# A change to a kernel

A Trainium2 kernel in raw Bass. Each change is traced through the code before it is run; then its result is given, and at the end why.

## The inputs

From the reference program:

~~~python
kernel_name = 'mk_gnn_resnorm_d4_gnn_r16_6c43f1'
~~~

The reference program's inputs, by name, type and shape:

~~~text
x: float32 [6250, 64]
src: int32 [200000]
dst: int32 [200000]
edge_attr_16: float32 [200000, 16]
edge_attr_8: float32 [200000, 8]
edge_weight: float32 [200000]
edge_weight1: float32 [200000, 1]
L0_gnn_w1: float32 [2, 64, 64]
L0_gnn_root1: float32 [64, 64]
L0_gnn_b1: float32 [64]
L0_gnn_w2: float32 [2, 64, 64]
L0_gnn_root2: float32 [64, 64]
L0_gnn_b2: float32 [64]
L1_gnn_weight: float32 [256, 64]
L1_gnn_bias: float32 [64]
L1_gnn_trans_weight: float32 [8, 64]
L1_gnn_attention_weight: float32 [64, 1]
L1_gnn_edge_attention_weight: float32 [64, 1]
L1_gnn_agg_weights: float32 [3]
L2_gnn_w1: float32 [64, 16]
L2_gnn_b1: float32 [16]
L2_gnn_w2: float32 [16, 32]
L2_gnn_b2: float32 [32]
L2_gnn_w3: float32 [32, 64]
L2_gnn_b3: float32 [64]
L2_gnn_lw: float32 [128, 64]
L2_gnn_lb: float32 [64]
L3_gnn_Wn: float32 [64, 64]
L3_gnn_We: float32 [16, 64]
L3_gnn_att_src: float32 [64]
L3_gnn_att_dst: float32 [64]
L3_gnn_att_edge: float32 [64]
~~~

## The kernel

This version passes the check below. Parts that the changes do not touch are left out, as marked.

~~~python
from contextlib import ExitStack
import numpy as np
import concourse.bass as bass
from concourse import mybir
from concourse.alu_op_type import AluOpType as ALU
F32 = mybir.dt.float32
BF16 = mybir.dt.bfloat16
I32 = mybir.dt.int32
ACT = mybir.ActivationFunctionType
AX = mybir.AxisListType
P = 128
N = 6250
C = 64
E = 200000
J = -(-N // P)
# ... lines 16 to 18 left out
EP = P * T
# ... lines 20 to 30 left out
RUN = C + LABELS + 2 * C
SLICE = 16
GROUP_SLOTS = 7
PICKS = 4
class Chain:
    def __init__(self, eng, sem, base=0):
        self.eng, self.sem, self.n = eng, sem, base
# ... lines 38 to 41 left out
class Signal:
    def __init__(self, sem):
        self.sem, self.base = sem, 0
def flat(ap):
    return ap.rearrange("p a b -> p (a b)")
def offsets(ap):
    return bass.IndirectOffsetOnAxis(ap=ap, axis=0)
def dense(nc, sig, xs, weights, out, width, store=None, bias=None, block=None, scope=None, prepare=None, ready=0):
    G = GROUP_SLOTS
    GROUPS = J // G
    with ExitStack() as ctx:
        ctx = scope or ctx
# ... lines 54 to 56 left out
        def sb(name, shape):
            return [ctx.enter_context(nc.sbuf_tensor(f"{name}{uid}_{b}", shape, F32)) for b in range(2)]
# ... lines 59 to 64 left out
        block = block or ctx.enter_context(nc.Block())
        dve_s = sig["dve_step"]
        dve_base, prepared = dve_s.base, [0]
        copied, turned, turned_sb, product, saved, moved = (sig[n] for n in ("copied", "turned", "turned_sb", "product", "saved", "moved"))
        def each_group(eng, body):
            with eng.Fori(0, GROUPS // 2) as j:
                body(2 * j, 0)
                body(2 * j + 1, 1)
            body(GROUPS - 1, 0)
        @block.vector
        def _(dve):
# ... lines 76 to 81 left out
            def add_bias(i, b):
# ... lines 83 to 86 left out
                nc.vector.tensor_tensor(out[:, bass.ds(i * G, G), 0:width], acc[b % ACCS][:, 0:G, 0:width], rows, ALU.add).then_inc(saved.sem, 1)
            if prepare:
                step = Chain(dve, dve_s.sem, dve_base)
                for i in range(GROUPS):
                    prepare(dve, step, i, slice(i * G, (i + 1) * G))
                    prepared[0] = (step.n - dve_base) // (i + 1)
                    copy_out(i, i % 2)
                    if i:
                        add_bias(i - 1, (i - 1) % 2)
                add_bias(GROUPS - 1, 0)
                dve_s.base = step.n
                return
            copy_out(0, 0)
            with dve.Fori(0, GROUPS // 2) as j:
                for b in range(2):
                    copy_out(2 * j + b + 1, 1 - b)
                    add_bias(2 * j + b, b)
            add_bias(GROUPS - 1, 0)
        @block.scalar
        def _(act):
            if ready:
                act.wait_ge(dve_s.sem, ready)
            def copy(i, b):
                act.wait_ge(turned.sem, turned.base + i - 1)
                if prepare:
                    act.wait_ge(dve_s.sem, dve_base + prepared[0] * (i + 1))
                for k in range(K):
                    ins = nc.scalar.activation(xin[k][b][:], xs[k][:, bass.ds(i * G, G), :], ACT.Copy)
                ins.then_inc(copied.sem, 1)
            def save(i, b):
                if bias is not None:
                    return
# ... lines 119 to 125 stand in the diff
            with act.Fori(0, GROUPS // 2 - 1) as j:
                for b in range(2):
                    copy(2 * j + b + 2, b)
                    save(2 * j + b, b)
            copy(GROUPS - 1, 0)
# ... lines 131 to 134 left out
        def _(pe):
            def turn(i, b):
                pe.wait_ge(copied.sem, copied.base + i + 1)
                pe.wait_ge(turned_sb.sem, turned_sb.base + i)
                pe.sem_inc(sig["rounds"].sem, 1)
                for k in range(K):
                    for g in range(G):
                        ins = nc.tensor.transpose(tp[k][0:k_dims[k], g, :], xin[k][b][:, g, :], sig["ident"][:])
                ins.then_inc(turned.sem, 1)
            def multiply(i, b):
                pe.wait_ge(turned_sb.sem, turned_sb.base + i + 1)
                pe.wait_ge(saved.sem, saved.base + i + 1 - ACCS)
                for g in range(G):
# ... lines 148 to 156 stand in the diff
                    turn(2 * j + b + 1, 1 - b)
                    multiply(2 * j + b, b)
            multiply(GROUPS - 1, 0)
        if store is not None:
            @block.sync
            def _(sp):
                def send(i, b):
                    sp.wait_ge(saved.sem, saved.base + i + 1)
                    sp.dma_start(store[:, bass.ds(i * G, G), :], out[:, bass.ds(i * G, G), 0:store.shape[2]]).then_inc(moved.sem, 16)
                each_group(sp, send)
                sp.wait_ge(moved.sem, moved.base + 16 * GROUPS)
            moved.base += 16 * GROUPS
        for s in (copied, turned, turned_sb, product, saved):
            s.base += GROUPS
def complete_and_fetch(nc, sig, carries, final, n_sum, width, fix_at, running, ends, agg, beside=None, groups=None):
    link, step_pen, use_pen = carries
    n_max = width - n_sum
    with ExitStack() as ctx:
        uid = nc.next_id()
        fixed = ctx.enter_context(nc.sbuf_tensor(f"fixed{uid}", [P, width], F32))
# ... lines 177 to 180 left out
        block = ctx.enter_context(nc.Block())
        fetched, pe_s, dve_s = sig["fetched"], sig["pe_step"], sig["dve_step"]
        @block.gpsimd
        def _(pool):
            pool.indirect_dma_start(out=fixed[:], out_offset=None, in_=running, in_offset=offsets(fix_at[:])).then_inc(fetched.sem, 16)
            pool.wait_ge(dve_s.sem, dve_s.base + (5 if n_max else 1))
            pool.indirect_dma_start(out=running, out_offset=offsets(fix_at[:]), in_=fixed[:], in_offset=None).then_inc(fetched.sem, 16)
            pool.wait_ge(fetched.sem, fetched.base + 32)
            for j in range(J):
                pool.indirect_dma_start(out=agg[:, j, :], out_offset=None, in_=running, in_offset=offsets(ends[:, j:j + 1])).then_inc(
                    groups[j // GROUP_SLOTS] if groups else fetched.sem, 16)
            if groups:
                for group in groups:
                    pool.wait_ge(group, 16 * GROUP_SLOTS)
            else:
                pool.wait_ge(fetched.sem, fetched.base + 32 + 16 * J)
        @block.tensor
        def _(pe):
            nc.tensor.matmul(ps[:, 0:n_sum], link[:], final[:, 0:n_sum], start=True, stop=True).then_inc(pe_s.sem, 1)
            if n_max:
                nc.tensor.transpose(pt[0:n_max, 0:P], final[:, n_sum:width], sig["ident"][:]).then_inc(pe_s.sem, 1)
                pe.wait_ge(dve_s.sem, dve_s.base + 4)
                nc.tensor.transpose(pt[:, P:P + n_max], run[0:n_max, 0:P], sig["ident"][0:n_max, 0:n_max]).then_inc(pe_s.sem, 1)
        @block.vector
        def _(dve):
            step = Chain(dve, dve_s.sem, dve_s.base)
            if n_max:
# ... lines 208 to 213 left out
                dve.wait_ge(fetched.sem, fetched.base + 16)
                nc.vector.tensor_tensor(fixed[:, n_sum:width], fixed[:, n_sum:width], pt[:, P:P + n_max], ALU.max)
            dve.wait_ge(pe_s.sem, pe_s.base + 1)
            dve.wait_ge(fetched.sem, fetched.base + 16)
            step(nc.vector.tensor_tensor(fixed[:, 0:n_sum], fixed[:, 0:n_sum], ps[:, 0:n_sum], ALU.add))
        fetched.base += 32 + (0 if groups else 16 * J)
        pe_s.base += 3 if n_max else 1
        dve_s.base += 5 if n_max else 1
        if beside:
            beside(block, ctx)
def spread(ap, n):
    return ap.unsqueeze(2).broadcast_to([ap.shape[0], ap.shape[1], n])
def repeat(ap, n):
    return ap.unsqueeze(1).broadcast_to([ap.shape[0], n, ap.shape[1]])
def carry_masks(nc, sig, first, last, link, step_pen, use_pen, block=None, scope=None, ready=None):
    with ExitStack() as ctx:
        uid = nc.next_id()
        ctx = scope or ctx
# ... lines 232 to 234 left out
        block = block or ctx.enter_context(nc.Block())
        pe_s, dve_s = sig["pe_step"], sig["dve_step"]
# ... lines 237 to 247 left out
            step(nc.vector.tensor_scalar(diag[:], sig["ident"][:], first, None, ALU.mult))
# ... lines 249 to 257 left out
def node_ranges(nc, sig, cnt, begin, end_row, begin_row, block=None, scope=None):
    with ExitStack() as ctx:
        uid = nc.next_id()
        ctx = scope or ctx
        upto = ctx.enter_context(nc.sbuf_tensor(f"upto{uid}", [P, J], F32))
        has = ctx.enter_context(nc.sbuf_tensor(f"has{uid}", [P, J], F32))
        tmp = ctx.enter_context(nc.sbuf_tensor(f"rtmp{uid}", [P, J], F32))
        ps = ctx.enter_context(nc.psum_tensor(f"pbefore{uid}", [P, 512], F32))
        block = block or ctx.enter_context(nc.Block())
        pe_s, dve_s = sig["pe_step"], sig["dve_step"]
# ... lines 268 to 272 left out
        def _(dve):
# ... lines 274 to 277 left out
            step(nc.vector.tensor_tensor(begin[:], upto[:], cnt[:], ALU.subtract))
            step(nc.vector.tensor_scalar(has[:], cnt[:], 0.0, None, ALU.is_gt))
            for ahead, rows, offset in ((upto, end_row, -1.0), (begin, begin_row, 0.0)):
                if rows is not None:
                    step(nc.vector.scalar_tensor_tensor(tmp[:], ahead[:], offset - EP, has[:], ALU.add, ALU.mult))
# ... lines 283 to 315 stand in the diff
    per = 2 + B + 2 * count + 4 * rank
    with ExitStack() as ctx:
        uid = nc.next_id()
        def sb(name, shape, dt=F32):
            return ctx.enter_context(nc.sbuf_tensor(f"{name}{uid}", shape, dt))
        def pair(name, shape, dt=F32):
            return [sb(f"{name}{h}_", shape, dt) for h in range(2)]
        def sem(name):
            return ctx.enter_context(nc.semaphore(f"{name}{uid}"))
# ... lines 325 to 352 left out
        block = ctx.enter_context(nc.Block())
# ... lines 354 to 357 left out
        def _(sp):
            for h, cut in enumerate((slice(0, C // 2), slice(C // 2, width))):
                sp.dma_start(running[EP:EP + 1, cut], zeros[0:1, cut]).then_inc(stored[h], 16)
# ... lines 361 to 369 left out
        def _(pool):
            with pool.Fori(0, IT) as i:
                for h in range(2):
                    pool.wait_ge(indexed[h], i + 1)
                    pool.sem_inc(sig["rounds"].sem, 1)
                    for k in range(B):
                        pool.indirect_dma_start(out=rows[h][:, k, :], out_offset=None, in_=table,
                                                in_offset=offsets(index[h][:, k:k + 1])).then_inc(gathered[h], 16)
        @block.scalar
        def _(act):
# ... lines 380 to 390 left out
            def stage_index(h, at):
                nc.scalar.copy(index[h][:], edge["src"][:, bass.ds(at, B)]).then_inc(indexed[h], 1)
            def ranks(i, h):
                n = (2 * i + h) * Q
                turn_out(n, 0)
                for q in range(Q):
                    act.wait_ge(same, n + q + 1)
                    nc.scalar.activation(flat(earlier[q % 2][:]), flat(p_same[:, 0:PAIRS, :]), ACT.Relu).then_inc(same_sb, 1)
# ... lines 399 to 402 left out
            def turn_out(n, q):
                act.wait_ge(turned, n + 1)
                nc.scalar.activation(flat(lo_t[q % 2][:]), flat(p_turn[:, 0:GROUP, :]), ACT.Copy)
                nc.scalar.activation(flat(lo_tf[q % 2][:]), flat(p_turn[:, 0:GROUP, :]), ACT.Copy).then_inc(turned_sb, 1)
# ... lines 407 to 423 left out
        if count or rank:
            @block.tensor
            def _(pe):
# ... lines 427 to 432 left out
                def turn(n, h, q):
                    pe.wait_ge(turned_sb, n + 1)
                    for k in range(GROUP):
                        ins = nc.tensor.transpose(p_turn[:, k, :], one_lo[h][:, q * GROUP + k, :], sig["ident_b"][:])
                    ins.then_inc(turned, 1)
# ... lines 438 to 453 left out
                        nc.tensor.matmul(p_seen[:, 0:J], sig["ident"][:], seen[q % 2][:], start=True, stop=False)
# ... lines 455 to 476 left out
        def _(dve):
# ... lines 478 to 495 left out
                    def step(ins):
                        ins.then_inc(stepped, 1)
                        n[0] += 1
                    def after():
                        dve.wait_ge(stepped, INIT + per * (2 * i + h) + n[0])
# ... lines 501 to 523 left out
            nc.vector.tensor_copy(final[:, 0:width], run[1][:, B - 1, :]).then_inc(stepped, 1)
def store_and_split(nc, sig, make, rows, width, table, parts):
    with ExitStack() as ctx:
        rest = ctx.enter_context(nc.sbuf_tensor(f"rest{nc.next_id()}", [P, J, width], F32))
        block = ctx.enter_context(nc.Block())
        on_vector(nc, sig, make, block)
        def body(step):
            left = rows
            for k, part in enumerate(parts):
                for c in range(width // SLICE):
                    cut = slice(c * SLICE, (c + 1) * SLICE)
# ... lines 535 to 540 left out
def graph_pass(nc, sig, table, width, edge, parts, running, final, zeros):
# ... lines 542 to 550 left out
    with ExitStack() as ctx:
        uid = nc.next_id()
        def sb(name, shape, dt=F32):
            return ctx.enter_context(nc.sbuf_tensor(f"{name}{uid}", shape, dt))
        def pair(name, shape, dt=F32):
            return [sb(f"{name}{h}_", shape, dt) for h in range(2)]
        def sem(name):
            return ctx.enter_context(nc.semaphore(f"{name}{uid}"))
# ... lines 559 to 571 left out
        block = ctx.enter_context(nc.Block())
        running_v = running[0:EP, :].rearrange("(p t) c -> p t c", p=P)
        @block.sync
        def _(sp):
            for h in range(2):
                cut = slice(h * width // 2, (h + 1) * width // 2)
                sp.dma_start(running[EP:EP + 1, cut], zeros[0:1, cut]).then_inc(stored[h], 16)
# ... lines 579 to 585 left out
        def _(pool):
            with pool.Fori(0, IT) as i:
                for h in range(2):
                    pool.wait_ge(indexed[h], i + 1)
                    pool.sem_inc(sig["rounds"].sem, 1)
                    for k in range(GATHERED):
                        pool.indirect_dma_start(out=rows[h][:, ON_CHIP + k, :], out_offset=None, in_=table,
                                                in_offset=offsets(index[h][:, k:k + 1])).then_inc(gathered[h], 16)
# ... lines 594 to 618 left out
            def turn(n, h):
                pe.wait_ge(stepped, INIT + per * n - AFTER_HOT)
                pe.sem_inc(sig["rounds"].sem, 1)
                for k in range(ON_CHIP):
                    ins = nc.tensor.transpose(p_turn[:, k, :], one_lo[h][:, k, :], sig["ident_b"][:])
                ins.then_inc(turned, 1)
# ... lines 625 to 650 left out
                    def step(ins):
                        ins.then_inc(stepped, 1)
                        n[0] += 1
                    def after(back=0):
                        dve.wait_ge(stepped, INIT + per * (2 * i + h) + n[0] - back)
# ... lines 656 to 689 left out
def spread_to_edges(nc, sig, block, node_rows, begin_row, edge_rows, table, first_key, first_rows, saved=0):
    with ExitStack() as ctx:
        fetched, moved = sig["fetched"], sig["moved"]
# ... lines 693 to 696 left out
                    pool.wait_ge(sig["saved"].sem, saved + j // 7 + 1)
# ... lines 698 to 703 left out
def attention_pass(nc, sig, table, edge, labels, label_rows, node_rows, first_rows, w_label, w_label_att, running, final, sent, zeros):
# ... lines 705 to 707 left out
    with ExitStack() as ctx:
        def sb(name, shape, dt=F32):
            return ctx.enter_context(nc.sbuf_tensor(name, shape, dt))
# ... lines 711 to 719 left out
        product = sb("a_product", [P, B, C])
# ... lines 721 to 728 left out
        block = ctx.enter_context(nc.Block())
# ... lines 730 to 815 left out
        def _(dve):
# ... lines 817 to 822 left out
                    def step(ins):
                        ins.then_inc(stepped, 1)
                        n[0] += 1
                    def after(back=0):
                        dve.wait_ge(stepped, INIT + per * (2 * i + h) + n[0] - back)
# ... lines 828 to 871 left out
            nc.vector.tensor_copy(final[:], run[1][:, B - 1, :]).then_inc(stepped, 1)
def source_pass(nc, sig, block, ctx, sent, w_labels, running, final, zeros):
    SUMS = C + LABELS
    PRODUCTS = B * C // 512
    per = 4 + 2 * B
    def sb(name, shape, dt=F32):
        return ctx.enter_context(nc.sbuf_tensor(name, shape, dt))
    def pair(name, shape, dt=F32):
        return [sb(f"{name}{h}", shape, dt) for h in range(2)]
    def sem(name):
        return ctx.enter_context(nc.semaphore(name))
# ... lines 883 to 897 left out
    def _(sp):
# ... lines 899 to 907 left out
        for h in range(2):
            cut = slice(h * RUN // 2, (h + 1) * RUN // 2)
            sp.dma_start(running[EP:EP + 1, cut], zeros[0:1, cut]).then_inc(stored[h], 16)
# ... lines 911 to 918 left out
    def _(act):
        act.sem_inc(turned, 1)
        with act.Fori(0, IT) as i:
            for h in range(2):
# ... lines 923 to 930 left out
                for m in range(PRODUCTS):
                    act.wait_ge(projected, PRODUCTS * n + m + 1)
                    cut = slice(m * B // PRODUCTS, (m + 1) * B // PRODUCTS)
                    nc.scalar.activation(peak[h][:, cut, C:2 * C], p_ef[:, cut, :], ACT.Copy).then_inc(peaked, 1)
    @block.tensor
    def _(pe):
        pe.sem_inc(peaked, PRODUCTS)
        with pe.Fori(0, IT) as i:
            for h in range(2):
# ... lines 940 to 943 left out
                nc.tensor.transpose(p_turn[:, 0:P], flat(label[:]), sig["ident"][:]).then_inc(turned, 1)
                pe.wait_ge(turned_sb, n + 1)
                for m in range(PRODUCTS):
                    cut = slice(m * B // PRODUCTS, (m + 1) * B // PRODUCTS)
                    nc.tensor.matmul(flat(p_ef[:, cut, :]), label_t[:], flat(w_labels[:, cut, :]), start=True, stop=True).then_inc(projected, 1)
    @block.vector
    def _(dve):
# ... lines 951 to 956 left out
                def step(ins):
                    ins.then_inc(stepped, 1)
                    n[0] += 1
                def after(back=0):
                    dve.wait_ge(stepped, INIT + per * (2 * i + h) + n[0] - back)
# ... lines 962 to 981 left out
        nc.vector.tensor_copy(final[:, 0:RUN], run[1][:, B - 1, :]).then_inc(stepped, 1)
def softmax_pass(nc, sig, table, edge, attrs, w_edge, w_edge_att, running, final, zeros):
    per = 13 + B + 1
    S, W = C + 1, C + 2
    with ExitStack() as ctx:
        def sb(name, shape, dt=F32):
            return ctx.enter_context(nc.sbuf_tensor(name, shape, dt))
        def pair(name, shape, dt=F32):
            return [sb(f"{name}{h}", shape, dt) for h in range(2)]
        def sem(name):
            return ctx.enter_context(nc.semaphore(name))
# ... lines 993 to 1006 left out
        block = ctx.enter_context(nc.Block())
# ... lines 1008 to 1010 left out
        def _(sp):
# ... lines 1012 to 1016 left out
            sp.dma_start(running[EP:EP + 1, :], zeros[0:1, 0:W]).then_inc(stored[0], 16)
# ... lines 1018 to 1028 left out
        def _(pool):
            with pool.Fori(0, IT) as i:
                for h in range(2):
                    pool.wait_ge(staged[h], i + 1)
                    pool.sem_inc(sig["rounds"].sem, 1)
                    for k in range(B):
                        pool.indirect_dma_start(out=rows[h][:, k, :], out_offset=None, in_=table,
                                                in_offset=offsets(index[h][:, k:k + 1])).then_inc(gathered[h], 16)
        @block.scalar
        def _(act):
            def stage(h, at):
                nc.scalar.activation(keep[h][:], edge["keep"][:, bass.ds(at, B)], ACT.Copy)
                nc.scalar.activation(at_dst[h][:], edge["at_dst"][:, bass.ds(at, B)], ACT.Copy)
                nc.scalar.copy(index[h][:], edge["src"][:, bass.ds(at, B)]).then_inc(staged[h], 1)
# ... lines 1043 to 1067 left out
        def _(dve):
            nc.vector.memset(run[1][:, B - 1, :], 0.0).then_inc(stepped, 1)
            nc.vector.memset(top[1][:, B:B + 1], -BIG).then_inc(stepped, INIT - 1)
            with dve.Fori(0, IT) as i:
                for h in range(2):
                    n = [0]
                    def step(ins):
                        ins.then_inc(stepped, 1)
                        n[0] += 1
                    def after(back=0):
                        dve.wait_ge(stepped, INIT + per * (2 * i + h) + n[0] - back)
# ... lines 1079 to 1107 left out
                        step(nc.vector.scalar_tensor_tensor(run[h][:, k, 0:S], before, factor[h][:, B + k:B + k + 1], msg[h][:, k, :], ALU.mult, ALU.add))
                    step(nc.vector.tensor_copy(run[h][:, :, S], top[h][:, 1:1 + B]))
# ... lines 1110 to 1116 stand in the diff
            return ctx.enter_context(nc.sbuf_tensor(name, shape, F32))
        fixed, diag, tops, weight_t, weight = sb("m_fixed", [P, W]), sb("m_diag", [P, P]), sb("m_tops", [P, P]), sb("m_weight_t", [P, P]), sb("m_weight", [P, P])
# ... lines 1119 to 1121 left out
        block = ctx.enter_context(nc.Block())
        fetched, pe_s, act_s, dve_s = sig["fetched"], sig["pe_step"], sig["act_step"], sig["dve_step"]
        @block.gpsimd
        def _(pool):
            pool.indirect_dma_start(out=fixed[:], out_offset=None, in_=running, in_offset=offsets(fix_at[:])).then_inc(fetched.sem, 16)
            pool.wait_ge(dve_s.sem, dve_s.base + 8)
# ... lines 1128 to 1135 stand in the diff
            pe.wait_ge(dve_s.sem, dve_s.base + 1)
            nc.tensor.matmul(ps[:, 0:P], sig["ones"][:], diag[:], start=True, stop=True).then_inc(pe_s.sem, 1)
            pe.wait_ge(act_s.sem, act_s.base + 1)
            nc.tensor.transpose(pt[:, P:2 * P], weight_t[:], sig["ident"][:]).then_inc(pe_s.sem, 1)
            pe.wait_ge(dve_s.sem, dve_s.base + 7)
            nc.tensor.matmul(ps[:, P:P + S], weight[:], final[:, 0:S], start=True, stop=True).then_inc(pe_s.sem, 1)
        @block.scalar
        def _(act):
            act.wait_ge(dve_s.sem, dve_s.base + 6)
            nc.scalar.activation(weight_t[:], tops[:], ACT.Exp, bias=neg[:]).then_inc(act_s.sem, 1)
            nc.scalar.activation(scale[:], fixed[:, S:W], ACT.Exp, bias=neg[:]).then_inc(act_s.sem, 1)
        @block.vector
        def _(dve):
            step = Chain(dve, dve_s.sem, dve_s.base)
            step(nc.vector.tensor_scalar(diag[:], sig["ident"][:], final[:, S:W], None, ALU.mult))
# ... lines 1151 to 1154 left out
            dve.wait_ge(fetched.sem, fetched.base + 16)
            step(nc.vector.tensor_tensor(top[:], top[:], fixed[:, S:W], ALU.max))
            step(nc.vector.tensor_scalar(neg[:], top[:], -1.0, None, ALU.mult))
            dve.wait_ge(pe_s.sem, pe_s.base + 3)
            step(nc.vector.tensor_copy(weight[:], pt[:, P:2 * P]))
# ... lines 1160 to 1169 stand in the diff
        @block.vector
        def _(dve):
            step = Chain(dve, sig["dve_step"].sem, sig["dve_step"].base)
            body(step)
            sig["dve_step"].base = step.n
def on_groups(nc, sig, prepare, block):
    @block.vector
    def _(dve):
        step = Chain(dve, sig["dve_step"].sem, sig["dve_step"].base)
        for g in range(J // GROUP_SLOTS):
            prepare(dve, step, g, slice(g * GROUP_SLOTS, (g + 1) * GROUP_SLOTS))
        sig["dve_step"].base = step.n
def moves(nc, sig, copies, block=None, after=0):
    with ExitStack() as ctx:
        block = block or ctx.enter_context(nc.Block())
# ... lines 1185 to 1188 left out
                sp.wait_ge(sig["dve_step"].sem, after)
# ... lines 1190 to 1193 left out
def gnn(nc, out, x, src, dst, u, ew, labels, label_rows, attrs, spline1, root1, bias01, spline2, root2, bias02,
        w_att, bias1, trans, trans_t, att, edge_att, agg_weights, gw1, gb1, gw2, gb2, gw3, gb3, lw, lb,
        wn, wn_t, we, we_t, att_src, att_dst, att_edge, stop=None):
    V = nc.vector
    with ExitStack() as ctx:
        def dram(name, shape):
            return nc.dram_tensor(name, shape, F32, kind="Internal").ap()
        def sb(name, shape, dt=F32, scope=ctx):
            return scope.enter_context(nc.sbuf_tensor(name, shape, dt))
        sig = {n: Signal(ctx.enter_context(nc.semaphore(n))) for n in
               ("copied", "turned", "turned_sb", "product", "saved", "fetched", "pe_step", "act_step", "dve_step", "pool_step", "moved", "rounds")}
        spline_table = dram("spline_table", [NP, 2 * C])
        att_table = dram("att_table", [NP, 2 * C + 1])
        gcn_table = [dram(f"gcn_table{k}", [NP, c]) for k, c in enumerate((16, 16, 32))]
        soft_table = dram("soft_table", [NP, C + 2])
        range_table = dram("range_table", [NP, 1])
        running = {w: dram(f"running{w}", [EP + 1, w]) for w in (C + 1, C, 16, 32, C + 2)}
# ... lines 1211 to 1232 left out
        first_dst, first_dst_f, last_dst_f, fix_dst = sb("first_dst", [P, 1], I32), sb("first_dst_f", [P, 1]), sb("last_dst_f", [P, 1]), sb("fix_dst", [P, 1], I32)
        link, step_pen, use_pen = sb("link", [P, P]), sb("step_pen", [P, P]), sb("use_pen", [P, P])
        xs = sb("xs", [P, J, C])
        y = sb("y", [P, J, C])
        final = sb("final", [P, 4 * C])
        cnt_dst, cnt_src, begin_dst, begin_src = (sb(n, [P, J]) for n in ("cnt_dst", "cnt_src", "begin_dst", "begin_src"))
        end_dst, first_at, end_src = (sb(n, [P, J], I32) for n in ("end_dst", "first_at", "end_src"))
        r_dst, r_src, ew_sum, dinv = (sb(n, [P, J]) for n in ("r_dst", "r_src", "ew_sum", "dinv"))
# ... lines 1241 to 1247 left out
        lws = [sb(f"lws{k}", [C, C]) for k in range(2)]
# ... lines 1249 to 1262 left out
        w0 = [sb(f"w0_{k}", [C, 3 * C], F32, l0) for k in range(2)]
        b0 = [sb(f"b0_{k}", [P, C], F32, l0) for k in range(2)]
# ... lines 1265 to 1340 left out
        carries = (link, step_pen, use_pen)
        with ExitStack() as tmp:
            d, own = sb("d", [P, J, 2 * C], F32, tmp), sb("own", [P, J, C], F32, tmp)
            h = sb("h0", [P, J, C], F32, tmp)
            dense(nc, sig, [xs], [w0[0][:, 0:2 * C]], d, 2 * C, nodes(spline_table))
            for k in range(2):
                node_rows, to = (xs, h) if k == 0 else (h, y)
                width = C + 1 if k == 0 else C
# ... lines 1349 to 1351 left out
                spline_pass(nc, sig, spline_table, width, edge, running[width], final, zeros,
                            cleared=() if k == 0 else (steps(begun_x), steps(begun_s)))
                with ExitStack() as fetch:
                    if k == 0:
                        node_ranges(nc, sig, cnt_dst, begin_dst, end_dst, first_at)
                    agg_k = sb(f"agg0_{k}", [P, J, width], F32, fetch)
                    groups = [fetch.enter_context(nc.semaphore(f"fetched0_{k}_{g}")) for g in range(J // GROUP_SLOTS)]
                    def mean_and_own(dve, step, g, cut):
                        dve.wait_ge(groups[g], 16 * GROUP_SLOTS)
                        step(V.tensor_tensor(to[:, cut, :], agg_k[:, cut, 0:C], spread(r_dst[:, cut], C), ALU.mult))
                        step(V.tensor_tensor(to[:, cut, :], to[:, cut, :], own[:, cut, :], ALU.add))
                    def inverse_degree(step):
# ... lines 1364 to 1380 stand in the diff
                            (out[LAST * J:N, :].unsqueeze(0), xs[LAST:LAST + 1, 0:REST, :])])
        if stop == 0:
            return finish()
        with ExitStack() as tmp:
# ... lines 1385 to 1387 left out
            with ExitStack() as rows:
                t1 = sb("t1", [P, J, 2 * C + 1], F32, rows)
                with ExitStack() as c2:
                    ps = c2.enter_context(nc.psum_tensor("p_label_att", [P, 512], F32))
                    block = c2.enter_context(nc.Block())
                    act_s, pe_s, dve_s = sig["act_step"], sig["pe_step"], sig["dve_step"]
                    TABLE, SHIFTED, DEGREES = dve_s.base + 4, dve_s.base + 6, dve_s.base + 9
                    @block.scalar
                    def _(act):
                        act.wait_ge(dve_s.sem, SHIFTED)
                        nc.scalar.activation(mix[:], mix[:], ACT.Exp).then_inc(act_s.sem, 1)
                        act.wait_ge(dve_s.sem, DEGREES)
                        nc.scalar.activation(dinv[:], ew_sum[:], ACT.Sqrt).then_inc(act_s.sem, 1)
# ... lines 1401 to 1406 left out
                    def _(dve):
# ... lines 1408 to 1425 left out
                        dve.wait_ge(act_s.sem, act_s.base + 1)
# ... lines 1427 to 1432 stand in the diff
                        dve_s.base = step.n
                    act_s.base += 2
# ... lines 1435 to 1449 left out
            ends = sb("ends", [P, 4], F32, tmp)
# ... lines 1451 to 1461 left out
            with nc.Block() as block:
                fetched, dve_s = sig["fetched"], sig["dve_step"]
                @block.gpsimd
                def _(pool):
                    pool.wait_ge(dve_s.sem, dve_s.base + 1)
                    pool.indirect_dma_start(out=end_first[:], out_offset=None, in_=range_table, in_offset=offsets(first_src[:])).then_inc(fetched.sem, 16)
                @block.vector
                def _(dve):
# ... lines 1470 to 1472 left out
                    dve.wait_ge(fetched.sem, fetched.base + 16)
                    step(V.tensor_tensor(fix_src[:], end_first[:], chunk_end[:], ALU.min))
                    dve_s.base = step.n
                fetched.base += 16
            comb_dst, comb_lab = sb("comb_dst", [P, J, 2 * C], F32, tmp), sb("comb_lab", [P, J, 2 * LABELS], F32, tmp)
            with ExitStack() as rows:
                agg_src = sb("agg_src", [P, J, RUN], F32, rows)
# ... lines 1480 to 1491 stand in the diff
            widths = (16, 16, 32)
            t = [sb(f"gt{k}", [P, J, c], F32, tmp) for k, c in enumerate(widths)]
            agg = [sb(f"gagg{k}", [P, J, c], F32, tmp) for k, c in enumerate(widths)]
            x2, x3, x4 = sb("x2", [P, J, 16], F32, tmp), sb("x3", [P, J, 32], F32, tmp), sb("x4", [P, J, C], F32, tmp)
            def convolve(k, make, beside):
                c = widths[k]
                with ExitStack() as split:
                    parts = [sb(f"part{k}_{n}", [P, c // SLICE, J, SLICE], BF16, split) for n in range(3)]
                    store_and_split(nc, sig, make, t[k], c, nodes(gcn_table[k]), parts)
                    edge = {"src": src_i, "src_lo": src_lo, "src_hi": src_hi, "keep": keep, "weight": ew_s}
                    graph_pass(nc, sig, gcn_table[k], c, edge, parts, running[c], final, zeros)
                with ExitStack() as fetch:
                    groups = [fetch.enter_context(nc.semaphore(f"fetched2_{k}_{g}")) for g in range(J // GROUP_SLOTS)]
                    def own_part(dve, step, g, cut):
                        dve.wait_ge(groups[g], 16 * GROUP_SLOTS)
                        step(V.tensor_tensor(agg[k][:, cut, :], agg[k][:, cut, :], t[k][:, cut, :], ALU.add))
                        step(V.tensor_tensor(agg[k][:, cut, :], agg[k][:, cut, :], spread(dinv[:, cut], c), ALU.mult))
                    complete_and_fetch(nc, sig, carries, final, c, c, fix_dst, running[c], end_dst, agg[k],
                                       beside=lambda block, scope: beside(block, scope, own_part), groups=groups)
            def relu(step, h):
                step(V.tensor_scalar(flat(h[:]), flat(h[:]), 0.0, None, ALU.max))
            def scaled(step, to, h, c):
                step(V.tensor_tensor(to[:], h[:], spread(dinv[:], c), ALU.mult))
            def second_table(step):
                step(V.tensor_tensor(agg[0][:], agg[0][:], repeat(gb[0][:], J), ALU.add))
                relu(step, agg[0])
# ... lines 1518 to 1521 left out
            def after_third(block, scope, own_part):
                dense(nc, sig, [xs], [lws[0][:]], y, C, bias=lbs[:], block=block, scope=scope)
                dense(nc, sig, [agg[2]], [w3[:]], x4, C, bias=gb[2][:], block=block, scope=scope, prepare=own_part)
            dense(nc, sig, [xs], [w1[:]], x2, 16)
            convolve(0, lambda step: scaled(step, t[0], x2, 16), lambda block, _, own_part: on_groups(nc, sig, own_part, block))
            convolve(1, second_table, lambda block, scope, own_part: dense(nc, sig, [agg[1]], [w2[:]], x3, 32, bias=gb[1][:], block=block, scope=scope, prepare=own_part))
# ... lines 1528 to 1534 stand in the diff
            t3 = sb("t3", [P, J, C + 2], F32, tmp)
            first_rows = sb("first_rows3", [P, C + 2], F32, tmp)
            at_dst, begun = sb("at_dst", [P, T + B], F32, tmp), sb("begun3", [P, T], F32, tmp)
            with ExitStack() as c2:
# ... lines 1539 to 1553 left out
            with ExitStack() as scope:
                block = scope.enter_context(nc.Block())
                saved = sig["saved"].base
# ... lines 1557 to 1560 left out
                step(V.memset(at_dst[:, T:T + B], 0.0))
                step(V.tensor_tensor_scan(at_dst[:, 0:T], keep[:, 0:T], begun[:], first_rows[:, C + 1:C + 2], ALU.mult, ALU.add))
# ... lines 1563 to 1576 stand in the diff
    from concourse.bass_utils import run_bass_kernel_spmd
    def chunks(name, fill):
# ... lines 1579 to 1612 left out
~~~

## The check

Each version is built for the chip and then run in the instruction-level simulator with its race detector on. The run must end, and the outputs must be finite and agree with the reference within bounds. A version can fail by a data race, a semaphore race, a deadlock, NaN or inf, wrong values, a read of memory that it has not written, or a refusal by the build. The simulator fills memory that was never written with NaN and refuses most reads of bytes that still belong to an earlier tile.

## Change 1, to the kernel above

~~~diff
--- before.py
+++ after.py
@@ -119,7 +119,12 @@
                 act.wait_ge(product.sem, product.base + i + 1)
                 nc.scalar.activation(out[:, bass.ds(i * G, G), 0:width], acc[b % ACCS][:, 0:G, 0:width], ACT.Copy).then_inc(saved.sem, 1)
             if prepare:
-                each_group(act, lambda i, b: (copy(i, b), save(i, b)))
+                copy(0, 0)
+                with act.Fori(0, GROUPS // 2) as j:
+                    for b in range(2):
+                        copy(2 * j + b + 1, 1 - b)
+                        save(2 * j + b, b)
+                save(GROUPS - 1, 0)
                 return
             copy(0, 0)
             copy(1, 1)
@@ -148,9 +153,6 @@
                     for k in range(K):
                         ins = nc.tensor.matmul(acc[b % ACCS][:, g, 0:width], xt[k][b][:, g, :], weights[k], start=(k == 0), stop=(k == K - 1))
                 ins.then_inc(product.sem, 1)
-            if prepare:
-                each_group(pe, lambda i, b: (turn(i, b), multiply(i, b)))
-                return
             turn(0, 0)
             with pe.Fori(0, GROUPS // 2) as j:
                 for b in range(2):
@@ -283,33 +285,40 @@
                     step(nc.vector.tensor_scalar(rows[:], tmp[:], float(EP), None, ALU.add))
         pe_s.base += 1
         dve_s.base += 4 + 2 * ((end_row is not None) + (begin_row is not None))
-def layer_norm(nc, sig, x, y, out):
+def layer_norm(nc, sig, y, out, block=None, scope=None, prepare=None):
     with ExitStack() as ctx:
         uid = nc.next_id()
+        ctx = scope or ctx
         s = ctx.enter_context(nc.sbuf_tensor(f"lnsum{uid}", [P, J], F32))
         sq = ctx.enter_context(nc.sbuf_tensor(f"lnsq{uid}", [P, J, C], F32))
         std = ctx.enter_context(nc.sbuf_tensor(f"lnstd{uid}", [P, J], F32))
-        block = ctx.enter_context(nc.Block())
+        block = block or ctx.enter_context(nc.Block())
         act_s, dve_s = sig["act_step"], sig["dve_step"]
+        cuts = [slice(g, g + GROUP_SLOTS) for g in range(0, J, GROUP_SLOTS)] if prepare else [slice(0, J)]
+        variances = []
         @block.vector
         def _(dve):
             step = Chain(dve, dve_s.sem, dve_s.base)
-            step(nc.vector.tensor_tensor(flat(y[:]), flat(x[:]), flat(y[:]), ALU.add))
-            step(nc.vector.tensor_reduce(s[:], y[:], AX.X, ALU.add))
-            step(nc.vector.tensor_scalar(s[:], s[:], 1.0 / C, None, ALU.mult))
-            step(nc.vector.tensor_tensor(y[:], y[:], spread(s[:], C), ALU.subtract))
-            step(nc.vector.tensor_tensor(flat(sq[:]), flat(y[:]), flat(y[:]), ALU.mult))
-            step(nc.vector.tensor_reduce(s[:], sq[:], AX.X, ALU.add))
-            step(nc.vector.tensor_scalar(s[:], s[:], 1.0 / C, 1e-5, ALU.mult, ALU.add))
-            dve.wait_ge(act_s.sem, act_s.base + 1)
-            step(nc.vector.reciprocal(s[:], std[:]))
-            step(nc.vector.tensor_tensor(out[:], y[:], spread(s[:], C), ALU.mult))
+            for g, cut in enumerate(cuts):
+                if prepare:
+                    prepare(dve, step, g, cut)
+                step(nc.vector.tensor_reduce(s[:, cut], y[:, cut, :], AX.X, ALU.add))
+                step(nc.vector.tensor_scalar(s[:, cut], s[:, cut], 1.0 / C, None, ALU.mult))
+                step(nc.vector.tensor_tensor(y[:, cut, :], y[:, cut, :], spread(s[:, cut], C), ALU.subtract))
+                step(nc.vector.tensor_tensor(sq[:, cut, :], y[:, cut, :], y[:, cut, :], ALU.mult))
+                step(nc.vector.tensor_reduce(s[:, cut], sq[:, cut, :], AX.X, ALU.add))
+                step(nc.vector.tensor_scalar(s[:, cut], s[:, cut], 1.0 / C, 1e-5, ALU.mult, ALU.add))
+                variances.append(step.n)
+                dve.wait_ge(act_s.sem, act_s.base + g + 1)
+                step(nc.vector.reciprocal(s[:, cut], std[:, cut]))
+                step(nc.vector.tensor_tensor(out[:, cut, :], y[:, cut, :], spread(s[:, cut], C), ALU.mult))
+            dve_s.base = step.n
         @block.scalar
         def _(act):
-            act.wait_ge(dve_s.sem, dve_s.base + 7)
-            nc.scalar.activation(std[:], s[:], ACT.Sqrt).then_inc(act_s.sem, 1)
-        act_s.base += 1
-        dve_s.base += 9
+            for cut, made in zip(cuts, variances):
+                act.wait_ge(dve_s.sem, made)
+                nc.scalar.activation(std[:, cut], s[:, cut], ACT.Sqrt).then_inc(act_s.sem, 1)
+        act_s.base += len(cuts)
 def spline_pass(nc, sig, table, width, edge, running, final, zeros, cleared=()):
     count, ranked, extra = "count" in edge, edge.get("ranked"), "extra" in edge
     rank = ranked is not None
@@ -1110,7 +1119,7 @@
                     assert n[0] == per, n
             dve.wait_ge(stepped, INIT + per * 2 * IT)
             nc.vector.tensor_copy(final[:], run[1][:, B - 1, :]).then_inc(stepped, 1)
-def complete_softmax(nc, sig, link, final, fix_at, running, ends, agg):
+def complete_softmax(nc, sig, link, final, fix_at, running, ends, agg, groups, beside):
     S, W = C + 1, C + 2
     with ExitStack() as ctx:
         def sb(name, shape):
@@ -1128,8 +1137,9 @@
             pool.indirect_dma_start(out=running, out_offset=offsets(fix_at[:]), in_=fixed[:], in_offset=None).then_inc(fetched.sem, 16)
             pool.wait_ge(fetched.sem, fetched.base + 32)
             for j in range(J):
-                pool.indirect_dma_start(out=agg[:, j, :], out_offset=None, in_=running, in_offset=offsets(ends[:, j:j + 1])).then_inc(fetched.sem, 16)
-            pool.wait_ge(fetched.sem, fetched.base + 32 + 16 * J)
+                pool.indirect_dma_start(out=agg[:, j, :], out_offset=None, in_=running, in_offset=offsets(ends[:, j:j + 1])).then_inc(groups[j // GROUP_SLOTS], 16)
+            for group in groups:
+                pool.wait_ge(group, 16 * GROUP_SLOTS)
         @block.tensor
         def _(pe):
             nc.tensor.transpose(pt[:, 0:P], link[:], sig["ident"][:]).then_inc(pe_s.sem, 1)
@@ -1160,10 +1170,11 @@
             dve.wait_ge(pe_s.sem, pe_s.base + 4)
             dve.wait_ge(act_s.sem, act_s.base + 2)
             step(nc.vector.scalar_tensor_tensor(fixed[:, 0:S], fixed[:, 0:S], scale[:], ps[:, P:P + S], ALU.mult, ALU.add))
-        fetched.base += 32 + 16 * J
+        fetched.base += 32
         pe_s.base += 4
         act_s.base += 2
         dve_s.base += 8
+        beside(block, ctx)
 def on_vector(nc, sig, body, block=None):
     with ExitStack() as ctx:
         block = block or ctx.enter_context(nc.Block())
@@ -1364,17 +1375,19 @@
                         step(V.tensor_scalar(r_dst[:], cnt_dst[:], 1.0, None, ALU.max))
                         step(V.reciprocal(r_dst[:], r_dst[:]))
                     def beside(block, scope):
-                        dense(nc, sig, [node_rows], [w0[k][:, 2 * C:3 * C]], own, C, bias=b0[k][:], block=block, scope=scope)
+                        dense(nc, sig, [node_rows], [w0[k][:, 2 * C:3 * C]], own, C, bias=b0[0][:] if k == 0 else y, block=block, scope=scope)
                         if k == 0:
                             on_vector(nc, sig, inverse_degree, block)
                             dense(nc, sig, [h], [w0[1][:, 0:2 * C]], d, 2 * C, nodes(spline_table), block=block, scope=scope, prepare=mean_and_own)
-                            on_vector(nc, sig, lambda step: step(V.tensor_copy(ew_sum[:], agg_k[:, :, C])), block)
+                            def keep_and_residual(step):
+                                step(V.tensor_copy(ew_sum[:], agg_k[:, :, C]))
+                                step(V.tensor_tensor(y[:], xs[:], repeat(b0[1][:], J), ALU.add))
+                            on_vector(nc, sig, keep_and_residual, block)
                         else:
                             node_ranges(nc, sig, cnt_src, begin_src, end_src, None, block, scope)
                             moves(nc, sig, later_weights, block)
-                            on_groups(nc, sig, mean_and_own, block)
+                            layer_norm(nc, sig, y, xs, block, scope, mean_and_own)
                     complete_and_fetch(nc, sig, carries, final, width, width, fix_dst, running[width], end_dst, agg_k, beside=beside, groups=groups)
-            layer_norm(nc, sig, xs, y, xs)
         l0.close()
         def finish():
             moves(nc, sig, [(out[0:LAST * J, :].rearrange("(p j) c -> p j c", j=J), xs[0:LAST, :, :]),
@@ -1427,6 +1440,7 @@
                         step(V.tensor_reduce(mix_sum[:], mix[:], AX.X, ALU.add))
                         step(V.reciprocal(mix_sum[:], mix_sum[:]))
                         step(V.tensor_scalar(mix[:], mix[:], mix_sum[:], None, ALU.mult))
+                        step(V.tensor_tensor(lws[0][:], lws[0][:], sig["ident"][0:C, 0:C], ALU.add))
                         dve.wait_ge(act_s.sem, act_s.base + 2)
                         step(V.reciprocal(dinv[:], dinv[:]))
                         step(V.tensor_tensor(dinv[:], dinv[:], some[:], ALU.mult))
@@ -1480,12 +1494,13 @@
                 def of_destinations(block, scope):
                     combine(agg_dst, 1, LABELS, 0, r_dst, comb_dst, block)
                     dense(nc, sig, [comb_dst], [w_dst[:]], y, C, bias=b1[:], block=block, scope=scope, ready=sig["dve_step"].base)
+                    on_vector(nc, sig, lambda step: step(V.tensor_tensor(y[:], y[:], xs[:], ALU.add)), block)
                 complete_and_fetch(nc, sig, (link_s, step_pen_s, use_pen_s), final, SUMS, RUN, fix_src, running_src, end_src, agg_src,
                                    beside=of_destinations)
                 comb_src = agg_dst[:, :, 0:2 * C]
                 combine(agg_src, 0, 0, C, r_src, comb_src)
             dense(nc, sig, [comb_src, comb_lab], [w_src[:], w_lab[:]], y, C, bias=y)
-            layer_norm(nc, sig, xs, y, xs)
+            layer_norm(nc, sig, y, xs)
         if stop == 1:
             return finish()
         with ExitStack() as tmp:
@@ -1528,7 +1543,7 @@
             convolve(2, third_table, after_third)
             on_vector(nc, sig, lambda step: relu(step, x4))
             dense(nc, sig, [x4], [lws[1][:]], y, C, bias=y)
-            layer_norm(nc, sig, xs, y, xs)
+            layer_norm(nc, sig, y, xs)
         if stop == 2:
             return finish()
         with ExitStack() as tmp:
@@ -1563,14 +1578,18 @@
             on_vector(nc, sig, held)
             softmax_pass(nc, sig, soft_table, {"src": src_i, "keep": keep, "at_dst": at_dst}, attrs, wes[:], w_edge_att[:], running[C + 2], final[:, 0:C + 2], zeros)
             agg = sb("agg3", [P, J, C + 2], F32, tmp)
-            complete_softmax(nc, sig, link, final, fix_dst, running[C + 2], end_dst, agg)
-            def normalised(step):
-                step(V.tensor_scalar(r_src[:], agg[:, :, C], 1.0e-8, None, ALU.add))
-                step(V.reciprocal(r_src[:], r_src[:]))
-                step(V.tensor_tensor(y[:], agg[:, :, 0:C], spread(r_src[:], C), ALU.mult))
-                step(V.tensor_tensor(flat(y[:]), flat(y[:]), flat(xs[:]), ALU.add))
-            on_vector(nc, sig, normalised)
-            layer_norm(nc, sig, xs, y, xs)
+            groups = [tmp.enter_context(nc.semaphore(f"fetched3_{g}")) for g in range(J // GROUP_SLOTS)]
+            def normalised(dve, step, g, cut):
+                dve.wait_ge(groups[g], 16 * GROUP_SLOTS)
+                step(V.tensor_scalar(r_src[:, cut], agg[:, cut, C], 1.0e-8, None, ALU.add))
+                step(V.reciprocal(r_src[:, cut], r_src[:, cut]))
+                step(V.tensor_tensor(y[:, cut, :], agg[:, cut, 0:C], spread(r_src[:, cut], C), ALU.mult))
+                step(V.tensor_tensor(y[:, cut, :], y[:, cut, :], twice[:, cut, :], ALU.add))
+            def after(block, scope):
+                on_vector(nc, sig, lambda step: step(V.tensor_tensor(twice[:], xs[:], xs[:], ALU.add)), block)
+                layer_norm(nc, sig, y, xs, block, scope, normalised)
+            twice = sb("twice", [P, J, C], F32, tmp)
+            complete_softmax(nc, sig, link, final, fix_dst, running[C + 2], end_dst, agg, groups, after)
         finish()
 def kernel(**inputs):
     import concourse.bacc as bacc
~~~

### Trace

1. Hunks in order.
- `dense`, scalar with `prepare`: copy(i+1) now comes before save(i). It touches xin, `copied`, `saved`.
- `dense`, tensor with `prepare`: the special branch goes and the common pipelined one is used. It touches tp, xt, acc.
- `layer_norm`: the residual add is dropped and optional groups of 7 slots come in. It touches s, sq, std, `act_step`, `dve_step`.
- `complete_softmax`: 7 semaphores replace `fetched` for the row fetches, and `beside` is called.
- Layer 0: bias=y for k=1, y = xs + b0[1] made in the k=0 block, `layer_norm` moved into the k=1 block.
- Weights block: `lws[0]` += identity.
- `of_destinations`: y += xs on Vector after a dense into y.
- Layers 1 and 2: shorter `layer_norm` calls.
- Softmax layer: groups, `twice`, grouped `normalised`.

2. `dense` pipeline, GROUPS = 49/7 = 7, so `Fori(0, 3)` covers i = 0..5.
- Scalar: copy 0, then (copy 1, save 0) up to (copy 6, save 5), then save 6.
- Tensor: turn 0, then (turn 1, multiply 0) up to (turn 6, multiply 5), then multiply 6.
- Vector: prepare 0, copy_out 0, prepare 1, copy_out 1, add_bias 0, and so on.
- Can a circle form? turn(1) needs `copied` 2, and copy(1) needs `prepared[0] * 2` = 4 steps, which prepare(1) gives without waiting on any product. add_bias(0) needs multiply(0), which sits behind turn(1). That is served before copy_out(1) can end.
- Middle, i = 3: copy(4) wants `turned` 3 and prepare(4). prepare(4) follows add_bias(2), which needs multiply(2). multiply(2) stands behind turn(3), whose copy(3) is already issued. No circle.
- Without bias, save(i) waits for product i+1. multiply(i) needs `saved` >= i+1-ACCS. With ACCS either 1 or 2 that is an earlier save, already ahead in the scalar queue.
- Buffers: copy(6, 0) and multiply(6, 0) agree in parity, and turn(i+1) waits for `turned_sb` i+1 before tp is overwritten. These two hunks hold.

3. `layer_norm` counts.
- `variances.append(step.n)` is taken after the step that makes s the variance, and the scalar waits on exactly that value. The vector closure runs first, as `prepared[0]` already requires, so the list is full when the scalar closure reads it.
- The reciprocal waits for `act_s.base + g + 1`: g = 0 gives +1, g = 6 gives +7. `act_s.base += len(cuts)` adds 7, or 1 ungrouped.
- In `complete_softmax` the base has already gone up by 2 when `beside` runs, so the two uses do not mix.
- s[:, cut] is rewritten only after the Sqrt read it. std cuts are disjoint.

4. Layer 0, k = 0: y = xs + b0[1] is stepped in `keep_and_residual`. k = 1: the dense into own adds y, then `mean_and_own` overwrites y by groups.
- Between the last own write and the first read of own stand the steps of `node_ranges` on the same queue. A step is called with an instruction already issued, so its wait can only come after that instruction. Those waits cover the earlier Vector write of own.
- The sum mean + h@w + b0[1] + xs equals the old one. xs is rewritten by `layer_norm`, but the k=1 dense reads h, so no other engine reads xs there.
- How `rows` is formed from bias=y when out is own is left out (lines 83 to 86). Only out=y with bias=y is shown elsewhere. Not decided.

5. `lws[0]` += identity: operands [64, 64] fp32 in SBUF, both from partition 0, legal for Vector.
- The new step comes after the mix steps and directly before the wait for `act_s.base + 2`, so TABLE, SHIFTED and DEGREES (+4, +6, +9) keep their meaning. `dve_s.base = step.n` absorbs the extra one.
- xs @ (lws0 + I) carries the residual into layer 2. The load of lws is in lines left out.

6. `of_destinations`: combine, then `dense(... [comb_dst] ... y, C, bias=b1[:] ...)`, then `on_vector` with `V.tensor_tensor(y[:], y[:], xs[:], ALU.add)`. What stands between the last write of y and this read?
- The dense has a bias, so `save` returns at once and Vector writes y by `add_bias`: `nc.vector.tensor_tensor(out[:, bass.ds(i * G, G), 0:width], ...).then_inc(saved.sem, 1)`.
- Without `prepare`, the vector closure ends in `add_bias(GROUPS - 1, 0)`. For i = 6 it writes y[:, 42:49, :] and raises `saved` to base + 7. Nothing after that line waits for it.
- `on_vector` then builds a Chain on `dve_step` and issues its body. Its first instruction is the argument of `step`, so it is issued before any wait that `step` makes. The dense raised `dve_step` nowhere, so no wait of that kind stands in front either.
- So the next Vector instruction reads all of y, slots 42 to 48 included, right behind their writer, with no wait on `saved` 7. The product wait inside `add_bias(6)` comes before the write and cannot cover it.

7. Does queue order close this? The Trainium skill's VectorE page says the DRAIN does not make a same-engine read-after-write safe, and reports stale tail columns when a `tensor_copy` reads the tail just written. A semaphore or one intervening Vector op removes it. Here there is neither. The kernel itself steps every dependent Vector pair through Chain. Unlike own in step 4, y has no stepped instruction between. The pair is unordered on every schedule.

8. Remaining: the softmax layer.
- `twice` is written by a stepped instruction, then `normalised` reads it behind that step's wait. Each group waits for 16 * 7 = 112 on its own semaphore, fresh and used once.
- r_src[:, cut] is [P, 7], matching agg[:, cut, C]. 2·xs replaces the two residual adds. xs is overwritten per group after `twice` is complete.
- `fetched.base += 32` matches the two DMAs left on it.
- Extra space is `twice` at 49·64·4 = 12544 bytes beside lnsq of the same size. The total cannot be formed.

9. Forecast: the met fault is the unguarded read of y in `of_destinations` behind `add_bias(6)`, certain in program order and met in layer 1, before later layers. The undecided `rows` form for bias=y is only possible. A data race is expected from the detector.

Verdict before the run: it fails with a data race (chance of passing: 10 in 100).

### Result

The version failed with a data race.

~~~text
RaceCondition: Single-core race (core 0)
READ(y) without proper synchronization with prior op WRITE(y) which is DVE instruction #14183, but this READ is only synchronized with DVE instructions through #14182.
Prior Instruction I-5896 : DVE TensorTensor wait:S[product]>=37 out=[dt.float32@y_set+2688:[[3136, 128], [1, 448]]] in=[dt.float32@acc5844_0_set:[[512, 128], [1, 448]], dt.float32@b1_set:[[64, 128], [0, 7], [1, 64]]] op=AluOpType.add  update:S[saved]++1
Current Instruction I-6021 : DVE TensorTensor out=[dt.float32@y_set:[[3136, 128], [1, 3136]]] in=[dt.float32@y_set:[[3136, 128], [1, 3136]], dt.float32@xs_set:[[3136, 128], [1, 3136]]] op=AluOpType.add  update:S[dve_step]++1
~~~

## Trying a fix

Step 6 found it. Prior I-5896 is `add_bias(6)`: offset 2688 = 42·64, 448 = 7·64, raising `saved`. Current I-6021 reads all 3136 elements without a wait, covered only through #14182, not #14183. A wait on `saved` at its raised base orders the pair; `dve_step` never counts that write.

~~~diff
--- before.py
+++ after.py
@@ -1495,5 +1495,8 @@
                     combine(agg_dst, 1, LABELS, 0, r_dst, comb_dst, block)
                     dense(nc, sig, [comb_dst], [w_dst[:]], y, C, bias=b1[:], block=block, scope=scope, ready=sig["dve_step"].base)
-                    on_vector(nc, sig, lambda step: step(V.tensor_tensor(y[:], y[:], xs[:], ALU.add)), block)
+                    def add_residual(step):
+                        step.eng.wait_ge(sig["saved"].sem, sig["saved"].base)
+                        step(V.tensor_tensor(y[:], y[:], xs[:], ALU.add))
+                    on_vector(nc, sig, add_residual, block)
                 complete_and_fetch(nc, sig, (link_s, step_pen_s, use_pen_s), final, SUMS, RUN, fix_src, running_src, end_src, agg_src,
                                    beside=of_destinations)
~~~

`dense` has added GROUPS to `saved.base` before `on_vector` runs, so the wait asks for all seven group writes, each already ahead on the Vector queue. The pair is ordered and no circle forms, since those writes never wait for the residual. No count, step total or tile changes. The remaining risk is a later fault that this race hid, most likely in the grouped softmax layer, whose counts agree as printed. A pass is expected. Chance of passing: 86 in 100.

The patched version stopped with an error in the simulator.

~~~text
RuntimeError: Attempt to update semaphore #128 fetched3_4 in software dma but it must start at 0 and instead its value is 196
~~~

### A second try, on top of the first

The first race no longer shows; another fault that it hid does. The message is Pool's: the fetches for slots 28 to 34 raise `fetched3_4`, #128, which already holds 196. `fetched3_0` to `fetched3_3` were used before it without complaint. So the seven names added by the change likely ran past the never-used semaphores, and the fifth received one that an earlier pass had raised and released uncleared; the owner is not printed. Allocating earlier would likely only move the shortage. A repair has to add no allocation and still give each group its own count. The k = 1 set of layer 0 supplies that if it stays held: each ended at 7·16 = 112, so both softmax waits become 224. `fetched` likewise carries its count through successive DMAs.

~~~diff
--- before.py
+++ after.py
@@ -1140,5 +1140,5 @@
                 pool.indirect_dma_start(out=agg[:, j, :], out_offset=None, in_=running, in_offset=offsets(ends[:, j:j + 1])).then_inc(groups[j // GROUP_SLOTS], 16)
             for group in groups:
-                pool.wait_ge(group, 16 * GROUP_SLOTS)
+                pool.wait_ge(group, 32 * GROUP_SLOTS)
         @block.tensor
         def _(pe):
@@ -1367,5 +1367,5 @@
                         node_ranges(nc, sig, cnt_dst, begin_dst, end_dst, first_at)
                     agg_k = sb(f"agg0_{k}", [P, J, width], F32, fetch)
-                    groups = [fetch.enter_context(nc.semaphore(f"fetched0_{k}_{g}")) for g in range(J // GROUP_SLOTS)]
+                    groups = landed = [ctx.enter_context(nc.semaphore(f"fetched0_{k}_{g}")) for g in range(J // GROUP_SLOTS)]
                     def mean_and_own(dve, step, g, cut):
                         dve.wait_ge(groups[g], 16 * GROUP_SLOTS)
@@ -1582,7 +1582,7 @@
             softmax_pass(nc, sig, soft_table, {"src": src_i, "keep": keep, "at_dst": at_dst}, attrs, wes[:], w_edge_att[:], running[C + 2], final[:, 0:C + 2], zeros)
             agg = sb("agg3", [P, J, C + 2], F32, tmp)
-            groups = [tmp.enter_context(nc.semaphore(f"fetched3_{g}")) for g in range(J // GROUP_SLOTS)]
+            groups = landed
             def normalised(dve, step, g, cut):
-                dve.wait_ge(groups[g], 16 * GROUP_SLOTS)
+                dve.wait_ge(groups[g], 32 * GROUP_SLOTS)
                 step(V.tensor_scalar(r_src[:, cut], agg[:, cut, C], 1.0e-8, None, ALU.add))
                 step(V.reciprocal(r_src[:, cut], r_src[:, cut]))
~~~

Softmax now takes no new semaphores, and each held group goes from 112 to 224 by seven more fetches from the same Pool queue. The first 112 were all waited for in layer 0, so 224 cannot be reached early. Fourteen semaphores stay held longer, which could still upset a later allocation if released ones were already being reused. The grouped softmax arithmetic has not yet been run to its end. A pass is likely. Chance of passing: 80 in 100.

The patched version passed the check.

The run confirms both patches together, in the simulator; the patched version was not run on a chip. The `saved` wait cures the race, and the held set cures the nonzero start. No streaming by groups is given up, but fourteen semaphores stay held, and the seven of k = 0 serve nothing later. That allocations ran past the never-used semaphores was a guess at left-out lines, and the pass does not prove it. Nor does the pass show that a repair had to add no allocation: new semaphores known to stand at 0 would also meet the message.

## Why change 1 failed

The first rule comes from the message and the Trainium skill's VectorE page: queue order on the Vector engine does not order a read after a write. Before the change, no printed line of this block read y after the dense, and the next printed use of y was in a later block.

Harm on a chip is unclear and not run. The page measured stale data where the next op read the just-written tail, but this reader, if it streams in ascending order, passes 2688 elements per partition before it reaches slot 42.

The second rule comes from the second message and the Trainium skill's DMA page: a semaphore that a software DMA raises has to be 0 at its first such use. Before the change, the softmax fetches counted on `fetched` from its tracked base. The 196 already exceeds the 112 waited for, so `normalised` could have passed its wait on group 4 before any of its rows landed.

The trace in hindsight. Step 6 decided the first fault, and the message confirms its writer, slots and reader. Step 7 supplied the rule. One sentence of step 7 is false as worded: "The kernel itself steps every dependent Vector pair through Chain." The printed passes, such as `softmax_pass`, order their Vector work with their own `step` and `after` on `stepped`. The verdict does not rest on it.

Step 6's "The dense raised `dve_step` nowhere" leaned partly on the left-out body of `copy_out`. The message does not show it directly, but it shows that I-6021 carries no wait and that nothing covers #14183, which is all the step needs.

Step 8 missed the second fault. "Each group waits for 16 * 7 = 112 on its own semaphore, fresh and used once" is false: the semaphore of group 4 came with a count left on it.

The patched version keeps `bias=y`, the pipelined `dense`, the grouped `layer_norm` and `twice`. Its pass settles for the simulator the doubts of steps 4 and 5, including the left-out form of `rows`, and the rest of step 8.

To carry over. When a change appends a Vector instruction to a block right after a helper on the same engine, check that the helper's last write has been waited for before a new read of the same bytes. A `step` that waits only after issuing its instruction does not protect the operands of the first instruction given to it. When a change adds semaphores, a new name does not prove a count of 0: check what may have used them before, or keep a semaphore held and carry its known base.
